# A change to a kernel

A Trainium2 kernel in raw Bass for eight cores. Each change is traced through the code before it is run; then its result is given, and at the end why.

## The inputs

From the reference program:

~~~python
kernel_name = 'mk_seq_postln_d1_jaxref_1024_fc5a3f'
def setup_inputs(seed: int = 0):
    np.random.seed(seed)
    _w = jnp.asarray
    def _L0_attn_setup():
        import jax, jax.numpy as jnp
        import numpy as np
        NUM_HEADS = 16
        key = jax.random.key(seed)
        ks = jax.random.split(key, 9)
        B, L, D = (8, 1024, 1024)
        H, dk, dv = (NUM_HEADS, 64, 64)
        s = 0.02
        return {'x': jax.random.normal(ks[0], (B, L, D), dtype=jnp.float32), 'Wq': jax.random.normal(ks[1], (D, H * dk), dtype=jnp.float32) * s, 'bq': jax.random.normal(ks[2], (H * dk,), dtype=jnp.float32) * s, 'Wk': jax.random.normal(ks[3], (D, H * dk), dtype=jnp.float32) * s, 'bk': jax.random.normal(ks[4], (H * dk,), dtype=jnp.float32) * s, 'Wv': jax.random.normal(ks[5], (D, H * dv), dtype=jnp.float32) * s, 'bv': jax.random.normal(ks[6], (H * dv,), dtype=jnp.float32) * s, 'Wo': jax.random.normal(ks[7], (H * dv, D), dtype=jnp.float32) * s, 'bo': jax.random.normal(ks[8], (D,), dtype=jnp.float32) * s}
    _L0_attn_in = _L0_attn_setup()
    def _L0_ffn_setup():
        import jax, jax.numpy as jnp
        import numpy as np
        EPS = 1e-05
        def _quantize(W):
            gamma = jnp.mean(jnp.abs(W))
            return jnp.clip(jnp.round(W / (gamma + EPS)), -1.0, 1.0)
        key = jax.random.key(seed)
        k_x, k_w1, k_b1, k_w2, k_b2 = jax.random.split(key, 5)
        n_embd = 1024
        d_ff = 4 * n_embd
        B, S = (4, 4096)
        bound1 = 1.0 / np.sqrt(n_embd)
        bound2 = 1.0 / np.sqrt(d_ff)
        x = jax.random.normal(k_x, (B, S, n_embd), dtype=jnp.float32)
        W1 = jax.random.uniform(k_w1, (d_ff, n_embd), jnp.float32, -bound1, bound1)
        b1 = jax.random.uniform(k_b1, (d_ff,), jnp.float32, -bound1, bound1)
        W2 = jax.random.uniform(k_w2, (n_embd, d_ff), jnp.float32, -bound2, bound2)
        b2 = jax.random.uniform(k_b2, (n_embd,), jnp.float32, -bound2, bound2)
        return {'x': x, 'W1': W1, 'b1': b1, 'W2': W2, 'b2': b2}
    _L0_ffn_in = _L0_ffn_setup()
    _d = {
        "L0_attn_x": _L0_attn_in["x"],
        "L0_attn_Wq": _L0_attn_in["Wq"],
        "L0_attn_bq": _L0_attn_in["bq"],
        "L0_attn_Wk": _L0_attn_in["Wk"],
        "L0_attn_bk": _L0_attn_in["bk"],
        "L0_attn_Wv": _L0_attn_in["Wv"],
        "L0_attn_bv": _L0_attn_in["bv"],
        "L0_attn_Wo": _L0_attn_in["Wo"],
        "L0_attn_bo": _L0_attn_in["bo"],
        "L0_ffn_W1": _L0_ffn_in["W1"],
        "L0_ffn_b1": _L0_ffn_in["b1"],
        "L0_ffn_W2": _L0_ffn_in["W2"],
        "L0_ffn_b2": _L0_ffn_in["b2"],
    }
    _x0 = _d["L0_attn_x"]
    _d["L0_attn_x"] = jax.random.normal(jax.random.fold_in(jax.random.key(seed), 1), (2, 8192, 1024), dtype=_x0.dtype)
    del _x0
    return _d
~~~

## The kernel

This version passes the check below. Parts that the changes do not touch are left out, as marked.

~~~python
import numpy as np
import concourse.bass as bass
import concourse.mybir as mybir
from concourse.bass_utils import run_bass_kernel_spmd
from contextlib import ExitStack
F32 = mybir.dt.float32
BF16 = mybir.dt.bfloat16
AF = mybir.ActivationFunctionType
ALU = mybir.AluOpType
AX = mybir.AxisListType
AP = bass.AP
NB = 4
NP = 8
STEPS = 64
HSTEPS = NP * STEPS
TOTAL = NB * HSTEPS
DRAIN = 3
PTR = 8
QR = 3
WR = 6
CR = 3
OR = 4
THR_LAG = 30
O_AT = 25
SOFT_SCALE = float(2.0 ** -10)
LN_EPS = 1e-5
QN = 4096 * 1024
RECS = 8
X_LAG = 30
NORM_LAG = 3
EARLY = 2
LN_GAP = 13
def slots_of(group):
    return 64 if group[0] == "f2" else 16
def ffn_groups(h, first=0):
    return ([("o", h, t) for t in range(first, 4)] + [("f1", h, i) for i in range(16)]
            + [("f2", h, i) for i in range(4)])
PRO = ([("k", 0, m) for m in range(4)] + [("q", 0, 0)] + [("v", 0, f) for f in range(4)])
HEADS = [[("q", 0, m) for m in range(1, 4)] + [("k", h, m) for h in range(1, 4) for m in range(4)]
         + [("v", h, f) for h in range(1, 4) for f in range(4)]
         + [("q", h, m) for h in range(1, 4) for m in range(4)]] + [ffn_groups(h) for h in range(3)]
HEADS[NB - 1] += [("o", NB - 1, t) for t in range(EARLY)]
ATT = [g for head in HEADS for g in head]
TAIL = ffn_groups(NB - 1, EARLY)
GROUPS = PRO + ATT + TAIL
GIDX = {g: i for i, g in enumerate(GROUPS)}
NPRO, NATT = len(PRO), len(PRO) + len(ATT)
def value_units(s):
    out = []
    for p in ((s - 3) // STEPS - 1, (s - 3) // STEPS):
        r = s - STEPS * p
        if not (0 <= p < NB * NP and 5 <= r <= STEPS + 2):
            continue
        if r < 7:
            out += [(p, 0, r - 5), (p, 1, r - 5)]
        else:
            g, second = (r - 3) // 2, (r - 3) % 2
            out.append((p, g, (g + 1 + second) % 2))
    return out
def value_count(p, g):
    return 2 * (32 * p + g) + 2 + (g == 0)
def is_switch(group, k):
    return k % 8 == 4 if group[0] == "f2" else k == 8
def plan():
    at = {}
    for h in range(NB):
        need = sum(slots_of(g) for g in HEADS[h])
        first = HSTEPS * h + (O_AT if h else 1)
        rate = need / (HSTEPS - (O_AT + LN_GAP + 8 if h else 16)) + 0.03
        s, credit, free = first, 0.0, 0
        for g in HEADS[h]:
            G, n = GIDX[g], slots_of(g)
            if g == ("f1", h - 1, 0):
                free = max(free, s + LN_GAP)
            if g == ("o", NB - 1, 0):
                free = max(free, at[GIDX["f2", NB - 2, 1]][-1] + X_LAG)
            at[G] = []
            while len(at[G]) < n:
                r = s % STEPS
                top = 0 if r in (5, 6) else 3 if r in (3, 4) else 2
                credit = min(credit + rate, 4.0)
                k = 0
                while s >= free and k < top and credit >= 1 and len(at[G]) < n:
                    if len(at[G]) == n - 1 and r in (1, 2, 3):
                        break
                    if k > 0 and is_switch(g, len(at[G])):
                        break
                    at[G].append(s)
                    k += 1
                    credit -= 1
                if len(at[G]) == n:
                    free = s + 2
                s += 1
        assert s <= HSTEPS * (h + 1) - 1, (h, s)
    return at
FILL_AT = plan()
FILL = [0] * (TOTAL + DRAIN)
for steps in FILL_AT.values():
    for one in steps:
        FILL[one] += 1
ENDS = {FILL_AT[G][-1]: G for G in range(NPRO, NATT)}
def bank(G):
    if G < NPRO:
        return G % 3, G - 3
    if G < NATT:
        return 0, (G - 1 if G > NPRO else 6)
    i = G - NATT
    return i % 3, (G - 3 if i >= 3 else G - 1 if i == 0 else -1)
def side_plan():
    ends = set(ENDS)
    norm, prep = {}, {}
    def is_free(s, long):
        return not (s in norm or s in ends or s - 1 in ends or s + 1 in ends or long and s + 2 in ends
                    or s % STEPS in (1, 2, 3) or long and s % STEPS == 0)
    for p in range(NB * NP - 1):
        s = STEPS * (p + 1) + 4
        for k in range(RECS + 2):
            while not is_free(s, False):
                s += 1
            norm[s] = (p, k)
            s += 1
    s = 6
    for i in range(128):
        while not is_free(s, i >= 64) or i >= 64 and s + 1 in norm:
            s += 1
        prep[s] = i
        s += 4 if i < 64 else 6
    return norm, prep
NORM, PREP = side_plan()
NORMED = {p: s for s, (p, k) in NORM.items() if k == RECS + 1}
assert all(NORMED[NP * h - 1] < HSTEPS * h + O_AT for h in range(1, NB))
THR_AT = {s: i // 32 for s, i in PREP.items() if i in (31, 63)}
QUANT_AT = {i - 64: s for s, i in PREP.items() if i >= 64}
def chunk_group(c):
    h, i = c // 48, c % 48
    if i < 16:
        return GIDX["f1", h, i], True
    return GIDX["f2", h, (i - 16) // 8], (i - 16) % 8 == 7
def chunk_inc(c):
    return sum(1 for k in range(c + 1) if not chunk_group(k)[1])
CHUNK_INC = [chunk_inc(c) for c in range(48 * NB)]
STAGED = [g for g in PRO + ATT if g[0] == "q" or (g[0] in "kv" and g[1] >= 1)]
SIDX = {g: i for i, g in enumerate(STAGED)}
def staged_count(n, ring):
    return sum(32 if STAGED[k][0] == "q" else 16 for k in range(n + 1) if k % ring == n % ring)
SR = 3
KV_AT = 22
def build_nc():
    nc = bass.Bass("TRN2", target_bir_lowering=False)
    def dram(name, shape, dtype=F32, kind="ExternalInput"):
        return nc.dram_tensor(name, shape, dtype, kind=kind)
    xh = dram("x", [2048, 1024])
    xth = dram("xT", [NB, 128, 4096])
    wh = {k: dram(n, [128, 8192]) for k, n in (("q", "Wq"), ("k", "Wk"), ("v", "Wv"), ("o", "Wo"))}
    bqh, bkh, boh, b2h = (dram(n, [1024]) for n in ("bq", "bk", "bo", "b2"))
    bvh, b1h = dram("bv", [128, 8]), dram("b1", [128, 32])
    w1h, w2h = dram("W1", [16, 128, 2048]), dram("W2", [16, 128, 2048])
    yh = dram("y", [2048, 1024], kind="ExternalOutput")
    wq1h = dram("wq1", [16, 128, 2048], BF16, "Internal")
    wq2h = dram("wq2", [16, 128, 2048], BF16, "Internal")
    qsh = dram("qs", [NB, 64, 8192], BF16, "Internal")
    ksh = dram("ks", [NB, 128, 4096], BF16, "Internal")
    vsh = dram("vs", [NB, 128, 4096], BF16, "Internal")
    gscrh = dram("gscr", [256], F32, "Internal")
    off = [16512]
    def alloc(name, shape, dtype):
        at = off[0]
        nbytes = shape[-1] * (2 if dtype == BF16 else 4)
        off[0] = at + ((nbytes + 31) // 32) * 32
        assert off[0] <= 229344, f"sbuf overflow at {name}: {off[0]}"
        return nc.alloc_sbuf_tensor_at(name, shape, dtype, offset=at)
    K = alloc("K", [128, 4096], BF16)
    V = alloc("V", [128, 8192], BF16)
    Q = alloc("Q", [128, QR * 1024], BF16)
    PT = alloc("PT", [128, PTR * 1024], BF16)
# ... lines 176 to 199 left out
    W = {"k": alloc("Wk_sb", [128, 8192], BF16), "v": alloc("Wv_sb", [128, 8192], BF16)}
# ... lines 201 to 213 left out
    with ExitStack() as es:
        E = es.enter_context
        psS = E(nc.psum_tensor("psS", [128, 2048], F32))
        psO = E(nc.psum_tensor("psO", [128, 1024], F32))
        psF = E(nc.psum_tensor("psF", [128, 1024], F32))
        def sem(name):
            return E(nc.semaphore(name))
# ... lines 221 to 234 left out
        pS, pV, pF, pW, pX = sem("pS"), sem("pV"), sem("pF"), sem("pW"), sem("pX")
        aExp = sem("aExp")
        vInit, vEv, vO, vRec, vMul = sem("vInit"), sem("vEv"), sem("vO"), sem("vRec"), sem("vMul")
# ... lines 238 to 241 left out
        def out_banks(G):
            i = bank(G)[0]
            if i == 0:
                return psF[:, 0:512], psF[:, 512:1024]
            at = (i - 1) * 1024
            return psS[:, at:at + 512], psS[:, at + 512:at + 1024]
        @blk.gpsimd
        def _(e):
            def load_xt(h):
                e.dma_start(xT[h % 3][:, :], AP(xth, h * 524288, [[4096, 128], [1, 4096]])
                            ).then_inc(sXT[h % 3], 16)
            def load_w(k):
                e.dma_start(W[k][:, :], wh[k].ap()[:, :]).then_inc(sW[k], 16)
# ... lines 255 to 261 left out
            def load_x1(h, t):
                if h > 0:
                    e.wait_ge(sY[t], 16 * h)
                e.dma_start(x1[:, t * 1024:t * 1024 + 1024],
                            AP(xh, (h * 512 + t * 128) * 1024, [[1024, 128], [1, 1024]])).then_inc(sX1[t], 16)
            def add_bo(h, t):
                e.wait_ge(sX1[t], 16 * (h + 1))
                e.tensor_tensor(x1[:, t * 1024:t * 1024 + 1024], x1[:, t * 1024:t * 1024 + 1024],
                                bo_bc[:, :], ALU.add).then_inc(gBo, 1)
            def add_b2(h, t):
                e.wait_ge(vLn1, 4 * h + t + 1)
                e.tensor_tensor(x1[:, t * 1024:t * 1024 + 1024], x1[:, t * 1024:t * 1024 + 1024],
                                b2_bc[:, :], ALU.add).then_inc(gB2, 1)
            def inverse_std(t, n):
                inverse[0] += 1
                e.wait_ge(vMv, inverse[0])
                if inverse[0] > 1:
                    e.wait_ge(gRstd, inverse[0] - 1)
                e.tensor_scalar(vareps[:, 0:n], AP(mv, 2 * t + 1, [[8, 128], [2, n]]), LN_EPS, None, ALU.add
                                ).then_inc(gVar, 1)
                e.wait_ge(gVar, inverse[0])
                e.tensor_tensor(rstd[:, t:t + n], vareps[:, 0:n], mhalf[:, 0:n], ALU.pow).then_inc(gRstd, 1)
# ... lines 284 to 286 left out
            for s in range(TOTAL):
# ... lines 288 to 291 left out
                if s in ENDS:
                    kind, h, i = GROUPS[ENDS[s]]
                    if (kind, h, i) == ("q", 0, 3):
                        e.wait_ge(pF, ENDS[s] + 1)
                        load_xt(3)
                    if kind == "v" and 4 * (h - 1) + i < 8:
                        m = 4 * (h - 1) + i
                        if m == 0:
                            e.wait_ge(pF, GIDX["k", 3, 3] + 1)
                        e.dma_start(Wo[:, m * 1024:m * 1024 + 1024],
                                    AP(wh["o"], m * 1024, [[8192, 128], [1, 1024]])).then_inc(sW["o"], 16)
# ... lines 303 to 319 left out
        def _(e):
# ... lines 321 to 340 left out
            def load_q(p):
                h, j = p // NP, p % NP
                n = SIDX["q", h, j // 2]
                e.wait_ge(sStg[n % SR], staged_count(n, SR))
                if p >= QR:
                    e.wait_ge(pS, STEPS * (p - QR + 1))
                for par in range(2):
                    e.dma_start(Q[64 * par:64 * par + 64, (p % QR) * 1024:(p % QR) * 1024 + 1024],
                                AP(qsh, h * 524288 + j * 1024, [[8192, 64], [1, 1024]])).then_inc(sQ[p % QR], 16)
            def load_kv(h, m):
                p = NP * h - 1
                if m == 0:
                    for kind in "kv":
                        for i in range(4):
                            n = SIDX[kind, h, i]
                            e.wait_ge(sStg[n % SR], staged_count(n, SR))
                e.wait_ge(pS, STEPS * p + 16 * m + 16)
                e.dma_start(K[:, m * 1024:m * 1024 + 1024],
                            AP(ksh, h * 524288 + m * 1024, [[4096, 128], [1, 1024]])).then_inc(sK[m], 16)
                e.wait_ge(pV, value_count(p, 8 * m + 7))
                for j in (2 * m, 2 * m + 1):
                    e.dma_start(AP(V, j * 1024, [[8192, 128], [128, 8], [1, 64]]),
                                AP(vsh, h * 524288 + j * 64, [[4096, 128], [512, 8], [1, 64]])).then_inc(sV[m], 16)
            def load_chunk(c):
                if c >= WR:
# ... lines 366 to 368 left out
                    else:
                        e.wait_ge(pW, CHUNK_INC[c - WR])
                else:
                    e.wait_ge(pF, GIDX["q", 3, 3] + 1)
                i = c % 48
                if i < 16:
                    e.dma_start(ring[c % WR][:, :], AP(wq1h, i * 262144, [[2048, 128], [1, 2048]])
                                ).then_inc(sRing[c % WR], 16)
                else:
                    e.dma_start(ring[c % WR][:, :], AP(wq2h, (i % 16) * 262144, [[2048, 128], [1, 2048]])
                                ).then_inc(sRing[c % WR], 16)
            def prep_load(i):
                if i >= CR:
                    e.wait_ge(vPrep, i - CR + 1)
                src = w1h if i % 64 < 32 else w2h
                e.dma_start(Wch[:, (i % CR) * 1024:(i % CR) * 1024 + 1024],
                            AP(src, (i % 32 // 2) * 262144 + (i % 2) * 1024, [[2048, 128], [1, 1024]])
                            ).then_inc(sWch[i % CR], 16)
            def prep_store(i):
                e.wait_ge(vPrep, i + 1)
                dst = wq1h if i % 64 < 32 else wq2h
                e.dma_start(AP(dst, (i % 32 // 2) * 262144 + (i % 2) * 1024, [[2048, 128], [1, 1024]]),
                            qout[:, (i % OR) * 1024:(i % OR) * 1024 + 1024]).then_inc(sQw[i % OR], 16)
            def store_sum(w):
                e.wait_ge(vGacc, w + 1)
                e.dma_start(AP(gscrh, 128 * w, [[1, 128], [1, 1]]), gacc[:, w:w + 1]).then_inc(sGs, 16)
            def load_sum(w):
                e.wait_ge(sGs, 16 * (w + 1))
                e.dma_start(grow[:, :], AP(gscrh, 128 * w, [[0, 128], [1, 128]])).then_inc(sGr, 16)
            def transpose_x1(h, t):
                e.wait_ge(vX1bf, 4 * h + t + 1)
                e.dma_start_transpose(AP(x1T, t * 128, [[4096, 128], [512, 8], [1, 128]]),
                                      x1bf[t % 2][:, :]).then_inc(sX1T[t % 2], 16)
            def store_y(h, t):
                e.wait_ge(vY, 4 * h + t + 1)
                e.dma_start(AP(yh, (h * 512 + t * 128) * 1024, [[1024, 128], [1, 1024]]),
                            x1[:, t * 1024:t * 1024 + 1024]).then_inc(sY[t], 16)
            store_stage(GIDX["q", 0, 0])
            load_q(0)
            load_q(1)
# ... lines 409 to 411 left out
            for i in range(CR):
                prep_load(i)
            chunk = 0
            for s in range(TOTAL):
                if s in ENDS:
                    G = ENDS[s]
                    kind, h, i = GROUPS[G]
                    if (kind, h, i) in SIDX:
                        store_stage(G)
                    if kind == "o":
                        transpose_x1(h, i)
                    if kind == "f2" and i % 2 == 1:
                        store_y(h, i - 1)
                        store_y(h, i)
                if s in PREP:
                    i = PREP[s]
                    if i + CR < 128:
                        prep_load(i + CR)
                    if i >= 64:
                        prep_store(i)
                if s in THR_AT:
                    store_sum(THR_AT[s])
                if s - THR_LAG // 2 in THR_AT:
                    load_sum(THR_AT[s - THR_LAG // 2])
                if s % STEPS == 20 and 2 <= s // STEPS + 1 < NB * NP:
                    load_q(s // STEPS + 1)
                if (s - KV_AT) % 16 == 0 and KV_AT <= (s + STEPS) % HSTEPS < KV_AT + STEPS:
                    h = (s + STEPS) // HSTEPS
                    if 1 <= h < NB:
                        load_kv(h, ((s + STEPS) % HSTEPS - KV_AT) // 16)
                while chunk < 48 * NB:
                    if chunk >= WR:
                        G, ends = chunk_group(chunk - WR)
                        if G >= NATT:
                            break
                        i = (chunk - WR) % 48
                        last = FILL_AT[G][15 if i < 16 else (i - 16) % 8 * 8 + 7]
                    else:
                        last = ENDS_OF["q", 3, 3]
                    if max(last, QUANT_AT[2 * chunk + 1] if chunk < 32 else 0) > s:
                        break
                    for n in (2 * chunk, 2 * chunk + 1) if chunk < 32 else ():
                        e.wait_ge(sQw[n % OR], 16 * (n // OR + 1))
                    load_chunk(chunk)
                    chunk += 1
            for t in range(EARLY, 4):
                transpose_x1(NB - 1, t)
            while chunk < 48 * NB:
                load_chunk(chunk)
                chunk += 1
            for t in range(4):
                store_y(NB - 1, t)
            for t in range(4):
                e.wait_ge(sY[t], 16 * NB)
        @blk.tensor
        def _(e):
            def group_wait(G, second):
                prev = bank(G)[1]
                if prev >= 0:
                    e.wait_ge(vEv, 2 * prev + 1 + second)
            def proj_operands(G, tile, kc, lo, hi):
                kind, h, i = GROUPS[G]
                w, x = W[kind], xT[h % 3]
                if kind == "v":
                    at = kc * 1024 + (2 * i + tile) * 128
                    return w[lo:hi, at:at + 128], x[lo:hi, kc * 512:kc * 512 + 512]
                at = kc * 1024 + tile * 512
                return x[lo:hi, kc * 512 + i * 128:kc * 512 + i * 128 + 128], w[lo:hi, at:at + 512]
            def out_operands(G, tile, m, lo, hi):
                t, at = GROUPS[G][2], m * 1024 + tile * 512
                return A2[lo:hi, m * 512 + t * 128:m * 512 + t * 128 + 128], Wo[lo:hi, at:at + 512]
            def ffn1_operands(G, tile, kc, lo, hi):
                _, h, i = GROUPS[G]
                at = tile * 1024 + kc * 128
                return ring[(48 * h + i) % WR][lo:hi, at:at + 128], x1T[lo:hi, kc * 512:kc * 512 + 512]
            def ffn2_operands(G, tile, oc, lo, hi):
                _, h, i = GROUPS[G]
                c = 48 * h + 16 + 8 * i + oc // 4
                at = oc * 512 + (i // 2 * 2 + tile) * 128
                return hT[lo:hi, at:at + 128], ring[c % WR][lo:hi, (oc % 4) * 512:(oc % 4) * 512 + 512]
            OPERANDS = {"k": proj_operands, "q": proj_operands, "v": proj_operands, "o": out_operands,
                        "f1": ffn1_operands, "f2": ffn2_operands}
            def group_inputs(G):
                kind, h, i = GROUPS[G]
                if kind in "kqv" and (i == 0 or G == NPRO):
                    e.wait_ge(sXT[h % 3], 16 * (h // 3 + 1))
                    e.wait_ge(sW[kind], 16)
                if kind == "o":
                    if i == 0:
                        e.wait_ge(sW["o"], 16 * 8)
                    e.wait_ge(vMul, 2 * (NP * h + 2 * i + 2))
                if kind == "f1":
                    if i == 0:
                        e.wait_ge(sX1T[0], 32 * (h + 1))
                        e.wait_ge(sX1T[1], 32 * (h + 1))
                    c = 48 * h + i
                    e.wait_ge(sRing[c % WR], 16 * (c // WR + 1))
                if kind == "f2" and i == 0:
                    e.wait_ge(vEv, 2 * G)
            def chunk_input(G, oc):
                _, h, i = GROUPS[G]
                c = 48 * h + 16 + 8 * i + oc // 4
                e.wait_ge(sRing[c % WR], 16 * (c // WR + 1))
            switches = [0]
            def filler_slots(G):
                kind = GROUPS[G][0]
                n = slots_of(GROUPS[G])
                X, Y = out_banks(G)
                def one(tile, kc, upper, out):
                    lo = 64 * upper
                    st, mv_ = OPERANDS[kind](G, tile, kc, lo, lo + 64)
                    first = k == 0
                    return e.matmul(out, st, mv_, start=first, stop=(k == n - 1), tile_position=(lo, 0))
                group_inputs(G)
                for k in range(n):
                    if kind == "f2":
                        c, u = k // 8, k % 8
                        kc, side = 4 * c + u % 4, (u // 4 + c) % 2
                        if u == 0:
                            chunk_input(G, kc)
                    else:
                        kc, side = k % 8, k // 8
                    if side == 0:
                        if k == 0:
                            group_wait(G, 0)
                        mm = one(0, kc, 0, X)
                        if k == 0:
                            group_wait(G, 1)
                        last = one(1, kc, 1, Y)
                    else:
                        mm = one(0, kc, 1, X)
                        last = one(1, kc, 0, Y)
                    if is_switch(GROUPS[G], k):
                        mm._wait_ge(pX, switches[0])
                    if k == n - 1:
                        last.then_inc(pF, 1)
                    elif is_switch(GROUPS[G], k + 1):
                        switches[0] += 1
                        last.then_inc(pX, 1)
                    elif kind == "f2" and k % 8 == 7:
                        last.then_inc(pW, 1)
                    yield
            def whole_group(G):
                kind = GROUPS[G][0]
                n = slots_of(GROUPS[G]) // 2
                X, Y = out_banks(G)
                group_inputs(G)
                for kc in range(n):
                    if kind == "f2" and kc % 4 == 0:
                        chunk_input(G, kc)
                    for tile, out in enumerate((X, Y)):
                        if kc == 0:
                            group_wait(G, tile)
                        st, mv_ = OPERANDS[kind](G, tile, kc, 0, 128)
                        mm = e.matmul(out, st, mv_, start=(kc == 0), stop=(kc == n - 1))
                    if kc == n - 1:
                        mm.then_inc(pF, 1)
                    elif kind == "f2" and kc % 4 == 3:
                        mm.then_inc(pW, 1)
            def filler():
                for G in range(NPRO, NATT):
                    yield from filler_slots(G)
            def scores(s):
                p, r = s // STEPS, s % STEPS
                h, g, half = p // NP, r // 2, r % 2
                if r == 0:
                    e.wait_ge(sQ[p % QR], 32 * (p // QR + 1))
                if p % NP == 0 and h >= 1 and r % 16 == 0:
                    e.wait_ge(sK[r // 16], 16 * h)
                if s == 0:
                    e.wait_ge(vEv, 2 * NPRO)
                at, q = (s % 2) * 1024, (p % QR) * 1024 + half * 512
                mm = e.matmul(psS[:, at:at + 512], K[0:64, g * 128:g * 128 + 128], Q[0:64, q:q + 512],
                              start=True, stop=True, tile_position=(0, 0))
                if s >= 2:
                    mm._wait_ge(aExp, s - 1)
                e.matmul(psS[:, at + 512:at + 1024], K[64:128, g * 128:g * 128 + 128], Q[64:128, q:q + 512],
                         start=True, stop=True, tile_position=(64, 0)).then_inc(pS, 1)
            side_now, done_units = [0], [0]
            def values(p, g, side):
                h, m, fb = p // NP, g // 8, g % 8
                if g == 0 and side == 0:
                    if p >= 1:
                        e.wait_ge(vO, p)
                if p % NP == 0 and h >= 1 and fb == 0:
                    e.wait_ge(sV[m], 32 * h)
                if p == NB * NP - 1 and g >= 30:
                    e.wait_ge(aExp, STEPS * p + 2 * g + 2)
                swapped = side != side_now[0]
                side_now[0] = side
                def one(half, odd, upper):
                    lo = 64 * upper
                    v = ((2 * m + odd) * 8 + fb) * 128
                    at = ((2 * g + half) % PTR) * 1024 + odd * 512
                    return e.matmul(psO[:, half * 512:half * 512 + 512],
                                    V[lo:lo + 64, v:v + 128], PT[lo:lo + 64, at:at + 512], start=(g == 0 and side == 0 and odd == 0),
                                    stop=(g == 31 and side == 1 and odd == 1), tile_position=(lo, 0))
                for odd in range(2):
                    mm = one(0, odd, side)
                    if odd == 0 and swapped:
                        mm._wait_ge(pV, done_units[0])
                    last = one(1, odd, 1 - side)
                last.then_inc(pV, 1)
                done_units[0] += 1
            for G in range(NPRO):
                whole_group(G)
            fill = filler()
            for s in range(TOTAL + DRAIN):
                if s < TOTAL:
                    scores(s)
                for _ in range(FILL[s]):
                    next(fill)
                for p, g, side in value_units(s):
                    values(p, g, side)
            for _ in fill:
                pass
            for G in range(NATT, len(GROUPS)):
                whole_group(G)
        @blk.scalar
        def _(e):
            e.wait_ge(vInit, 1)
            e.activation(warm[0:1, 8:16], warm[0:1, 0:8], AF.Exp)
            for s in range(TOTAL):
                if s >= PTR and s % 2 == 0:
                    e.wait_ge(pV, value_count((s - PTR) // STEPS, (s - PTR) % STEPS // 2))
                e.activation(PT[:, (s % PTR) * 1024:(s % PTR) * 1024 + 1024],
                             psS[:, (s % 2) * 1024:(s % 2) * 1024 + 1024], AF.Exp, scale=SOFT_SCALE
                             )._wait_ge(pS, s + 1).then_inc(aExp, 1)
        @blk.vector
        def _(e):
            own = [0]
            def done(ins):
                own[0] += 1
                ins.then_inc(vOwn, 1)
                e.wait_ge(vOwn, own[0])
            e.memset(warm[0:1, 0:8], 0.0).then_inc(vInit, 1)
            e.memset(AP(V, 64, [[8192, 128], [128, 64], [1, 64]]), 1.0)
            def evacuate(G):
                kind, h, i = GROUPS[G]
                X, Y = out_banks(G)
                e.wait_ge(pF, G + 1)
                for tile, ps in enumerate((X, Y)):
                    if kind in "kqv":
                        n, at = SIDX.get((kind, h, i)), i * 1024 + tile * 512
                        if n is None:
                            dst = (K[:, at:at + 512] if kind == "k" else
                                   AP(V, (2 * i + tile) * 128, [[8192, 128], [1024, 8], [1, 64]]))
                        else:
                            if n >= SR and tile == 0:
                                e.wait_ge(sStg[n % SR], staged_count(n - SR, SR))
                            dst = stg[:, (n % SR) * 1024 + tile * 512:(n % SR) * 1024 + tile * 512 + 512]
                        if kind == "v":
                            ins = e.tensor_scalar(dst, ps, bvc[:, 2 * i + tile:2 * i + tile + 1], None, ALU.add)
                        else:
                            bias = bk_bc if kind == "k" else bq_bc
                            ins = e.tensor_tensor(dst, ps, bias[:, tile * 512:tile * 512 + 512], ALU.add)
                    elif kind == "o":
                        if tile == 0:
                            e.wait_ge(gBo, 4 * h + i + 1)
                        at = i * 1024 + tile * 512
                        ins = e.tensor_tensor(x1[:, at:at + 512], ps, x1[:, at:at + 512], ALU.add)
                    elif kind == "f1":
                        oc = 2 * i + tile
                        ins = e.tensor_scalar(hT[:, oc * 512:oc * 512 + 512], ps, b1c[:, oc:oc + 1], 0.0,
                                              ALU.add, ALU.max)
                    else:
                        t = i // 2 * 2 + tile
                        if i % 2 == 0:
                            e.wait_ge(gB2, 4 * h + t + 1)
                        at = t * 1024 + (i % 2) * 512
                        ins = e.tensor_tensor(x1[:, at:at + 512], ps, x1[:, at:at + 512], ALU.add)
                    ins.then_inc(vEv, 1)
                if kind == "o":
                    half_moments(G, i, 0)
                    half_moments(G, i, 1)
                    moments((i,))
                if kind == "f2":
                    half_moments(G, i // 2 * 2, i % 2)
                    half_moments(G, i // 2 * 2 + 1, i % 2)
                    if i % 2 == 1:
                        moments((i - 1, i))
            def half_moments(G, t, half):
                e.wait_ge(vEv, 2 * G + 1 + (half if GROUPS[G][0] == "o" else t % 2))
                if half == 0 and moved[0] > 0:
                    e.wait_ge(vMv, moved[0])
                at = t * 1024 + half * 512
                e.bn_stats(stats[:, t * 12 + half * 6:t * 12 + half * 6 + 6], x1[:, at:at + 512]).then_inc(vSt, 1)
                halves[0] += 1
            def moments(tiles):
                e.wait_ge(vSt, halves[0])
                for t in tiles:
                    ins = e.bn_aggr(mv[:, 2 * t:2 * t + 2], stats[:, t * 12:t * 12 + 12])
                ins.then_inc(vMv, 1)
                moved[0] += 1
                e.wait_ge(vMv, moved[0])
            moved, halves, normed = [0], [0], [0]
            def norm1(h, t):
                normed[0] += 1
                e.wait_ge(gRstd, normed[0])
                k = 2 * h + t // 2
                if k >= 1:
                    e.wait_ge(sX1T[t % 2], 16 * k)
                x = x1[:, t * 1024:t * 1024 + 1024]
                e.tensor_scalar(x1bf[t % 2][:, :], x, mv[:, 2 * t:2 * t + 1], rstd[:, t:t + 1],
                                ALU.subtract, ALU.mult).then_inc(vX1bf, 1)
                e.wait_ge(vX1bf, 4 * h + t + 1)
                e.tensor_scalar(x, x, mv[:, 2 * t:2 * t + 1], rstd[:, t:t + 1],
                                ALU.subtract, ALU.mult).then_inc(vLn1, 1)
            def norm2(h, t):
                if t % 2 == 0:
                    normed[0] += 1
                e.wait_ge(gRstd, normed[0])
                x = x1[:, t * 1024:t * 1024 + 1024]
                e.tensor_scalar(x, x, mv[:, 2 * t:2 * t + 1], rstd[:, t:t + 1],
                                ALU.subtract, ALU.mult).then_inc(vY, 1)
            def normalize(G):
                kind, h, i = GROUPS[G]
                if kind == "o":
                    norm1(h, i)
                elif kind == "f2" and i % 2 == 1:
                    norm2(h, i - 1)
                    norm2(h, i)
# ... lines 734 to 752 left out
            def threshold(w):
                e.wait_ge(sGr, 16 * (w + 1))
                done(e.reduce_sum(gsum[:, w:w + 1], grow[:, :], AX.X))
                c1, c2 = 0.5 / QN, 0.5 * LN_EPS
                e.tensor_scalar(thr[:, 2 * w:2 * w + 1], gsum[:, w:w + 1], c1, c2, ALU.mult, ALU.add)
                done(e.tensor_scalar(thr[:, 2 * w + 1:2 * w + 2], gsum[:, w:w + 1], -c1, -c2, ALU.mult, ALU.add))
            def take_sums(p):
                e.wait_ge(pV, STEPS * (p + 1))
                if p >= 1:
                    e.wait_ge(vMul, 2 * p)
                e.tensor_copy(o_sb[:, 0:512], psO[:, 0:512])
                e.tensor_copy(o_sb[:, 512:1024], psO[:, 512:1024]).then_inc(vO, 1)
            def invert(p, k):
                if k == 0:
                    e.wait_ge(vO, p + 1)
                c = k * (1024 // RECS)
                e.reciprocal(rec[:, c:c + 1024 // RECS], o_sb[64:128, c:c + 1024 // RECS]).then_inc(vRec, 1)
            def divide(p, par):
                if par == 0:
                    e.wait_ge(vRec, RECS * (p + 1))
                e.tensor_tensor(AP(A2, par * 64 * 4096 + (p % NP) * 64, [[4096, 64], [512, 8], [1, 64]]),
                                AP(o_sb, par, [[1024, 64], [2, 8], [16, 64]]),
                                AP(rec, par, [[1024, 64], [2, 8], [16, 64]]), ALU.mult).then_inc(vMul, 1)
            def normalize_queries(p, k):
                if k < RECS:
                    invert(p, k)
                else:
                    divide(p, k - RECS)
            e.wait_ge(sBias, 4 * 16)
            for G in range(NPRO):
                evacuate(G)
            thr_due = {}
            for s in range(TOTAL + 2):
                p, r = s // STEPS - 1, s % STEPS
                if s in ENDS:
                    evacuate(ENDS[s])
                if s - NORM_LAG in ENDS:
                    normalize(ENDS[s - NORM_LAG])
                if r == 2 and p >= 0:
                    take_sums(p)
                if s in NORM:
                    normalize_queries(*NORM[s])
                if s in PREP:
                    prepare(PREP[s])
                    if s in THR_AT:
                        thr_due[s + THR_LAG] = THR_AT[s]
                if s in thr_due:
                    threshold(thr_due[s])
            p = NB * NP - 1
            take_sums(p)
            for G in ENDS.values():
                if FILL_AT[G][-1] + NORM_LAG >= TOTAL + 2:
                    normalize(G)
            for k in range(RECS + 2):
                normalize_queries(p, k)
            for G in range(NATT, len(GROUPS)):
                evacuate(G)
                normalize(G)
    return nc
ENDS_OF = {GROUPS[G]: s for s, G in ENDS.items()}
def kernel(L0_attn_x, L0_attn_Wq, L0_attn_bq, L0_attn_Wk, L0_attn_bk,
           L0_attn_Wv, L0_attn_bv, L0_attn_Wo, L0_attn_bo,
           L0_ffn_W1, L0_ffn_b1, L0_ffn_W2, L0_ffn_b2):
    def f32(a):
        return np.ascontiguousarray(np.asarray(a, dtype=np.float32))
    def rows(w):
        return f32(f32(w).reshape(8, 128, 1024).transpose(1, 0, 2).reshape(128, 8192))
    x = f32(L0_attn_x).reshape(16384, 1024)
    com = dict(
        Wq=rows(L0_attn_Wq), Wk=rows(L0_attn_Wk), Wv=rows(L0_attn_Wv), Wo=rows(L0_attn_Wo),
        bq=f32(L0_attn_bq), bk=f32(L0_attn_bk), bo=f32(L0_attn_bo), b2=f32(L0_ffn_b2),
        bv=f32(f32(L0_attn_bv).reshape(8, 128).T), b1=f32(f32(L0_ffn_b1).reshape(32, 128).T),
# ... lines 825 to 829 left out
    for c in range(8):
        xc = x[c * 2048:(c + 1) * 2048]
        xt = xc.reshape(NB, 64, 8, 8, 128).transpose(0, 4, 3, 2, 1).reshape(NB, 128, 4096)
        in_maps.append(dict(com, x=f32(xc), xT=f32(xt)))
    res = run_bass_kernel_spmd(nc, in_maps, core_ids=list(range(8)))
    out = np.concatenate([np.asarray(r["y"], np.float32) for r in res.results], axis=0)
    return out.reshape(2, 8192, 1024)
~~~

## The check

Each version is built for the chip and then run in the instruction-level simulator with its race detector on. The run must end, and the outputs must be finite and agree with the reference within bounds. A version can fail by a data race, a semaphore race, a deadlock, NaN or inf, wrong values, a read of memory that it has not written, or a refusal by the build. The simulator fills memory that was never written with NaN and refuses most reads of bytes that still belong to an earlier tile. The race detector takes semaphore waits and drains, with what follows from them, as order. Queue order serves between TensorE's matmuls and transposes, except in the row-tile case below; on another engine it does not order a compute instruction's write after an earlier compute instruction's read, whatever the distance. It also counts as data races, when nothing orders them, two engines on one PSUM bank and 32-partition quadrant, reads included; two matmuls from different row tiles of one tiling mode into one bank and quadrant; and two Pool instructions in which different Q7 cores both read or both write the same 16 partitions, the cores being counted from each operand's start partition. A wait on an engine's compute instruction covers its earlier compute instructions. Most reads of SBUF or PSUM bytes last written under another tensor's name are refused, padding included.

## Change 1, to the kernel above

~~~diff
--- before.py
+++ after.py
@@ -15,13 +15,13 @@
 HSTEPS = NP * STEPS
 TOTAL = NB * HSTEPS
 DRAIN = 3
-PTR = 8
+PTR = 12
 QR = 3
 WR = 6
 CR = 3
 OR = 4
 THR_LAG = 30
-O_AT = 25
+O_AT = 28
 SOFT_SCALE = float(2.0 ** -10)
 LN_EPS = 1e-5
 QN = 4096 * 1024
@@ -30,75 +30,89 @@
 NORM_LAG = 3
 EARLY = 2
 LN_GAP = 13
+RATE = 3.22
+EXP_SLOTS = 4.2
+PAUSE = 8
 def slots_of(group):
     return 64 if group[0] == "f2" else 16
 def ffn_groups(h, first=0):
     return ([("o", h, t) for t in range(first, 4)] + [("f1", h, i) for i in range(16)]
             + [("f2", h, i) for i in range(4)])
 PRO = ([("k", 0, m) for m in range(4)] + [("q", 0, 0)] + [("v", 0, f) for f in range(4)])
-HEADS = [[("q", 0, m) for m in range(1, 4)] + [("k", h, m) for h in range(1, 4) for m in range(4)]
-         + [("v", h, f) for h in range(1, 4) for f in range(4)]
-         + [("q", h, m) for h in range(1, 4) for m in range(4)]] + [ffn_groups(h) for h in range(3)]
-HEADS[NB - 1] += [("o", NB - 1, t) for t in range(EARLY)]
-ATT = [g for head in HEADS for g in head]
+ATT = ([("q", 0, m) for m in range(1, 4)] + [("k", h, m) for h in range(1, 4) for m in range(4)]
+       + [("v", h, f) for h in range(1, 4) for f in range(4)]
+       + [("q", h, m) for h in range(1, 4) for m in range(4)]
+       + [g for h in range(3) for g in ffn_groups(h)] + [("o", NB - 1, t) for t in range(EARLY)])
 TAIL = ffn_groups(NB - 1, EARLY)
 GROUPS = PRO + ATT + TAIL
 GIDX = {g: i for i, g in enumerate(GROUPS)}
 NPRO, NATT = len(PRO), len(PRO) + len(ATT)
-def value_units(s):
-    out = []
-    for p in ((s - 3) // STEPS - 1, (s - 3) // STEPS):
-        r = s - STEPS * p
-        if not (0 <= p < NB * NP and 5 <= r <= STEPS + 2):
-            continue
-        if r < 7:
-            out += [(p, 0, r - 5), (p, 1, r - 5)]
-        else:
-            g, second = (r - 3) // 2, (r - 3) % 2
-            out.append((p, g, (g + 1 + second) % 2))
-    return out
+UNITS = [(p, g, (b + i) % 2, odd) for p in range(NB * NP) for b in range(16) for i in range(2)
+         for g in (2 * b, 2 * b + 1) for odd in range(2)]
 def value_count(p, g):
-    return 2 * (32 * p + g) + 2 + (g == 0)
+    return 64 * p + 4 * (g // 2) + 3 + g % 2
 def is_switch(group, k):
     return k % 8 == 4 if group[0] == "f2" else k == 8
 def plan():
-    at = {}
-    for h in range(NB):
-        need = sum(slots_of(g) for g in HEADS[h])
-        first = HSTEPS * h + (O_AT if h else 1)
-        rate = need / (HSTEPS - (O_AT + LN_GAP + 8 if h else 16)) + 0.03
-        s, credit, free = first, 0.0, 0
-        for g in HEADS[h]:
-            G, n = GIDX[g], slots_of(g)
-            if g == ("f1", h - 1, 0):
-                free = max(free, s + LN_GAP)
-            if g == ("o", NB - 1, 0):
-                free = max(free, at[GIDX["f2", NB - 2, 1]][-1] + X_LAG)
-            at[G] = []
-            while len(at[G]) < n:
-                r = s % STEPS
-                top = 0 if r in (5, 6) else 3 if r in (3, 4) else 2
-                credit = min(credit + rate, 4.0)
-                k = 0
-                while s >= free and k < top and credit >= 1 and len(at[G]) < n:
-                    if len(at[G]) == n - 1 and r in (1, 2, 3):
-                        break
-                    if k > 0 and is_switch(g, len(at[G])):
-                        break
-                    at[G].append(s)
-                    k += 1
-                    credit -= 1
-                if len(at[G]) == n:
-                    free = s + 2
-                s += 1
-        assert s <= HSTEPS * (h + 1) - 1, (h, s)
-    return at
-FILL_AT = plan()
-FILL = [0] * (TOTAL + DRAIN)
-for steps in FILL_AT.values():
-    for one in steps:
-        FILL[one] += 1
+    due, after = [0.0] * len(UNITS), TOTAL + 2.0
+    for u in reversed(range(len(UNITS))):
+        p, g, _, _ = UNITS[u]
+        due[u] = min(STEPS * p + 2 * g + PTR - 2 + 0.67, after)
+        after = due[u] - (2.3 if u % 128 == 0 else 0.34)
+    rows, at, sums = [], {}, {}
+    clock, last_exp, exp_before = 0.0, 0.0, 0.0
+    u, value_free = 0, 0.0
+    G, k, filler_free, filler_step = NPRO, 0, 0.0, 1
+    credit = 0.0
+    for s in range(TOTAL + DRAIN):
+        row, kind = [], ""
+        if s < TOTAL:
+            clock = max(clock, exp_before + 0.5) + 1
+            exp_before, last_exp = last_exp, max(last_exp, clock + 1.2) + EXP_SLOTS
+            credit = min(credit + RATE, 4.5)
+        else:
+            credit = 99.0
+        while credit >= 1:
+            value = (u < len(UNITS) and s >= STEPS * UNITS[u][0] + 2 * UNITS[u][1] + 3 and clock >= value_free
+                     and not (kind == "value" and u % 8 == 4))
+            fill = s < TOTAL and G < NATT and s >= filler_step and clock >= filler_free
+            if fill:
+                switch = is_switch(GROUPS[G], k)
+                if kind == "fill" and switch:
+                    fill = False
+                if k == slots_of(GROUPS[G]) - 1 and (clock < value_free or u % 128 > 120):
+                    fill = False
+            if value and (not fill or due[u] <= s + len(row) / 3):
+                row.append(UNITS[u])
+                kind = "value"
+                u += 1
+                if u % 128 == 0:
+                    value_free = clock + 1 + PAUSE
+                    sums[u // 128 - 1] = s
+            elif fill:
+                row.append(G)
+                kind = "fill"
+                at.setdefault(G, []).append(s)
+                k += 1
+                if k == slots_of(GROUPS[G]):
+                    G, k, filler_free = G + 1, 0, clock + 1 + PAUSE
+                    name, h, i = GROUPS[G]
+                    if name == "o":
+                        filler_step = HSTEPS * h + STEPS * (2 * i + 2) + O_AT
+                        if h > 0:
+                            filler_step = max(filler_step, at[GIDX["f2", h - 1, i // 2 * 2 + 1]][-1] + X_LAG)
+                    if (name, i) == ("f1", 0):
+                        filler_step = s + LN_GAP
+            else:
+                break
+            clock += 1
+            credit -= 1
+        rows.append(row)
+    assert u == len(UNITS) and G == NATT, (u, G, k)
+    return rows, at, sums
+SLOTS, FILL_AT, SUMS_AT = plan()
 ENDS = {FILL_AT[G][-1]: G for G in range(NPRO, NATT)}
+SUMS_TAKEN = {s: p for p, s in SUMS_AT.items()}
 def bank(G):
     if G < NPRO:
         return G % 3, G - 3
@@ -107,13 +121,13 @@
     i = G - NATT
     return i % 3, (G - 3 if i >= 3 else G - 1 if i == 0 else -1)
 def side_plan():
-    ends = set(ENDS)
+    ends, taken = set(ENDS), set(SUMS_AT.values())
     norm, prep = {}, {}
     def is_free(s, long):
-        return not (s in norm or s in ends or s - 1 in ends or s + 1 in ends or long and s + 2 in ends
-                    or s % STEPS in (1, 2, 3) or long and s % STEPS == 0)
+        near = (s - 1, s, s + 1, s + 2) if long else (s - 1, s, s + 1)
+        return not (s in norm or any(n in ends or n in taken for n in near))
     for p in range(NB * NP - 1):
-        s = STEPS * (p + 1) + 4
+        s = SUMS_AT[p] + 2
         for k in range(RECS + 2):
             while not is_free(s, False):
                 s += 1
@@ -128,7 +142,7 @@
     return norm, prep
 NORM, PREP = side_plan()
 NORMED = {p: s for s, (p, k) in NORM.items() if k == RECS + 1}
-assert all(NORMED[NP * h - 1] < HSTEPS * h + O_AT for h in range(1, NB))
+assert all(NORMED[NP * h + 2 * t + 1] < FILL_AT[GIDX["o", h, t]][0] for _, h, t in ATT if _ == "o")
 THR_AT = {s: i // 32 for s, i in PREP.items() if i in (31, 63)}
 QUANT_AT = {i - 64: s for s, i in PREP.items() if i >= 64}
 def chunk_group(c):
@@ -144,7 +158,7 @@
 def staged_count(n, ring):
     return sum(32 if STAGED[k][0] == "q" else 16 for k in range(n + 1) if k % ring == n % ring)
 SR = 3
-KV_AT = 22
+KV_AT = 26
 def build_nc():
     nc = bass.Bass("TRN2", target_bir_lowering=False)
     def dram(name, shape, dtype=F32, kind="ExternalInput"):
@@ -588,41 +602,39 @@
                 e.matmul(psS[:, at + 512:at + 1024], K[64:128, g * 128:g * 128 + 128], Q[64:128, q:q + 512],
                          start=True, stop=True, tile_position=(64, 0)).then_inc(pS, 1)
             side_now, done_units = [0], [0]
-            def values(p, g, side):
-                h, m, fb = p // NP, g // 8, g % 8
-                if g == 0 and side == 0:
-                    if p >= 1:
-                        e.wait_ge(vO, p)
-                if p % NP == 0 and h >= 1 and fb == 0:
+            def values(s, p, g, side, odd):
+                h, m, fb, first = p // NP, g // 8, g % 8, side == g // 2 % 2
+                if g == 0 and first and odd == 0 and p >= 1:
+                    e.wait_ge(vO, p)
+                if p % NP == 0 and h >= 1 and fb == 0 and first and odd == 0:
                     e.wait_ge(sV[m], 32 * h)
-                if p == NB * NP - 1 and g >= 30:
+                if s >= TOTAL:
                     e.wait_ge(aExp, STEPS * p + 2 * g + 2)
-                swapped = side != side_now[0]
-                side_now[0] = side
-                def one(half, odd, upper):
-                    lo = 64 * upper
-                    v = ((2 * m + odd) * 8 + fb) * 128
-                    at = ((2 * g + half) % PTR) * 1024 + odd * 512
-                    return e.matmul(psO[:, half * 512:half * 512 + 512],
-                                    V[lo:lo + 64, v:v + 128], PT[lo:lo + 64, at:at + 512], start=(g == 0 and side == 0 and odd == 0),
-                                    stop=(g == 31 and side == 1 and odd == 1), tile_position=(lo, 0))
-                for odd in range(2):
-                    mm = one(0, odd, side)
-                    if odd == 0 and swapped:
-                        mm._wait_ge(pV, done_units[0])
-                    last = one(1, odd, 1 - side)
-                last.then_inc(pV, 1)
-                done_units[0] += 1
+                v = ((2 * m + odd) * 8 + fb) * 128
+                def one(half, upper):
+                    lo, at = 64 * upper, ((STEPS * p + 2 * g + half) % PTR) * 1024 + odd * 512
+                    return e.matmul(psO[:, half * 512:half * 512 + 512], V[lo:lo + 64, v:v + 128],
+                                    PT[lo:lo + 64, at:at + 512], start=(g == 0 and first and odd == 0),
+                                    stop=(g == 31 and not first and odd == 1), tile_position=(lo, 0))
+                mm = one(0, side)
+                if side != side_now[0]:
+                    mm._wait_ge(pV, done_units[0])
+                    side_now[0] = side
+                last = one(1, 1 - side)
+                if odd == 1:
+                    last.then_inc(pV, 1)
+                    done_units[0] += 1
             for G in range(NPRO):
                 whole_group(G)
             fill = filler()
             for s in range(TOTAL + DRAIN):
                 if s < TOTAL:
                     scores(s)
-                for _ in range(FILL[s]):
-                    next(fill)
-                for p, g, side in value_units(s):
-                    values(p, g, side)
+                for slot in SLOTS[s]:
+                    if slot in FILL_AT:
+                        next(fill)
+                    else:
+                        values(s, *slot)
             for _ in fill:
                 pass
             for G in range(NATT, len(GROUPS)):
@@ -783,13 +795,12 @@
                 evacuate(G)
             thr_due = {}
             for s in range(TOTAL + 2):
-                p, r = s // STEPS - 1, s % STEPS
                 if s in ENDS:
                     evacuate(ENDS[s])
                 if s - NORM_LAG in ENDS:
                     normalize(ENDS[s - NORM_LAG])
-                if r == 2 and p >= 0:
-                    take_sums(p)
+                if s in SUMS_TAKEN and SUMS_TAKEN[s] < NB * NP - 1:
+                    take_sums(SUMS_TAKEN[s])
                 if s in NORM:
                     normalize_queries(*NORM[s])
                 if s in PREP:
~~~

### Trace

1. The hunks in order.
- Constants: `PTR` 8 to 12 (PT grows), `O_AT` 25 to 28, new `RATE`, `EXP_SLOTS`, `PAUSE`.
- `HEADS` is folded into `ATT`; `UNITS` is new and `value_count` has a new formula; `plan` emits rows that mix value units and filler slots, and records `SUMS_AT`.
- `side_plan` follows `SUMS_AT`; the assert on A2 becomes one per "o" group; `KV_AT` is 22 to 26.
- `values` is split by `odd` (psO, PT, V, pV, vO, sV, aExp). The tensor loop walks `SLOTS`. The vector loop takes sums at `SUMS_TAKEN`.

2. Unit order and pV. For b=0, `UNITS` gives side 0: g0 odd 0, g0 odd 1, g1 odd 0, g1 odd 1; then side 1 the same. That is 16*2*2*2 = 128 units per pair and 64 increments, because `if odd == 1` guards `last.then_inc(pV, 1)`. Both sides of g=0 are complete at 3, of g=1 at 4. `value_count(p, g) = 64*p + 4*(g//2) + 3 + g%2` gives 3 and 4. For g=31 it gives 64, which agrees with `STEPS * (p + 1)` in `take_sums`.

3. Do row tiles meet in one psO bank? On side 0, half 0 uses rows 0-63 and half 1 rows 64-127; side 1 swaps them. Block b ends on side (b+1)%2, and block b+1 starts on it. Pair end: b=15, i=1 is side 0, and the next pair starts on side 0. Each swap therefore falls at u%8==4, where the previous unit had odd==1. `mm._wait_ge(pV, done_units[0])` then covers every earlier matmul, and the one for the other bank is queued behind it. Ordered.

4. Start flags. The first unit of a pair has g=0, side 0, `first` true, odd 0: both banks start once. `stop` is on g=31, side 0, not first (31//2%2 = 1), odd 1, the last unit. The clearing matmul in each bank precedes all others of the pair, as the Trainium skill's PSUM page requires of an accumulation group.

5. PT slots. The exp of step s writes s%12; values read `(STEPS * p + 2 * g + half) % PTR`. 64 is not a multiple of 12, and both sides now use the absolute step. Exp step 64 writes slot 4; values p=1, g=0, half 0 read 64%12 = 4. Before s=64 is written, the wait is value_count(0, 26) = 55, both sides of the reader of steps 52 and 53. Step 65 reuses 53 under the same wait.

6. Is exp finished before a value reads PT? `plan` demands s >= 64p+2g+3, and `scores(s)` waits aExp s-1 >= 64p+2g+2, both halves. At s >= TOTAL the explicit wait serves. The last units wait aExp 2048, which also frees psS for the tail groups that have no previous bank.

7. Can scalar and tensor lock? Scores of row s need exp s-2, which needs values of steps down to s-14. A value for x=64p+2g must be issued by row x+13. Due is at most x+10.67 and is checked against `s + len(row) / 3`. For g=2b the second side follows g=2b+1's first side, available at x+5. At a pair boundary the preceding unit is due 2.3 earlier, and the pause of 9 clocks is about two steps at 4.2 per step. The margin of about three rows holds.

8. psO reuse. `e.wait_ge(vO, p)` stands before the first unit of pair p. The vector takes sums at the row in which the last unit is issued. Could a filler end land between and need evacuation first? `clock < value_free or u % 128 > 120` forbids it near the boundary. Within one row, evacuation waits directly for PE only through pF, and the next pair or group begins at least 8 clocks later, so no cycle.

9. `take_sums(p)` also waits vMul 2p. NORM of p-1 starts at SUMS+2 and takes ten free steps, while pairs are about 64 steps apart. Emitted earlier in the vector program.

10. A2. Slot budget: 3.22-2 = 1.22 fillers per step; 624 projection slots end near step 511. Then "o" of head 0 runs at about 512-565; divide of p=8 comes after its sums near 580, behind the vector's evacuation of o(0,0). For o(1,3), the earliest step is 512+512+28 = 1052; sums of p=15 come by about 1032, ten norm steps end near 1043, so the assert holds. `wait_ge(vMul, 2 * (NP * h + 2 * i + 2))` orders the data in any case.

11. Sync program order. Could `load_q` wait on a stage stored later? q(1,0) is the 28th filler group, ending near 367; its load is at 468. `load_kv(1, 0)` is at 474, after all v groups. Its pV wait is 64p+16m+16, due by row 64p+16m+24.67, before KV_AT=26. K part m=3 loads at 522, needed at 560. All orders hold.

12. Quantised chunks. Prep items of the second half run from about 300 at some 7.5 steps each, ending near 780. f1 begins near 580 and needs chunk i at 13-step intervals; f2's chunk 31 is used near 890. Loads precede uses.

13. Does `plan` finish? Fillers total 624+1728+32 = 2384, about 1954 steps at 1.22. Head 2's o(2,3) starts at 1564 or later, f1 near 1585, f2 ends near 2005, and 32 slots more land near 2035. That is tight below 2048, and `assert ... G == NATT` would stop a miss. At the end, row 2049 gives g=31 on the first side, stops at the switch, and row 2050 gives the last four; DRAIN=3 suffices.

14. Space. PT grows by 4*1024*2 = 8192 bytes per partition. The allocations are mostly in the left-out lines, and overlays are suggested by waits such as the one on k(3,3) before Wo. The total cannot be formed, so this stays an open risk.

15. Left-out Pool lines (load_x1, add_bo triggers) cannot be checked against o groups that may now begin a little before the head boundary, at about 1500. The visible `X_LAG` term in `plan` now covers every head above 0.

16. Weighing. No printed race, count or start flag fails. The riskiest new access is the PT rewrite with a ring of 12, closed by `e.wait_ge(pV, value_count((s - PTR) // STEPS, ...))`. The remaining risks are the SBUF total and the planner's assert. The forecast is a pass.

Verdict before the run: it passes the check (chance of passing: 73 in 100).

### Result

The version deadlocked.

~~~text
DeadlockException: Deadlock detected!
simulate(): machine quiescent with 7 timeline(s) still parked — deadlock:
  Core 0: DVE waits for PE, PE waits for SP, SP waits for DVE.
  Core 0: DVE is stuck at I-24003 (EventSemaphore, just before kernel.py:694): pF (Sem150) is 69 and must be >= 70. PE I-9359 (Matmult, kernel.py:538) would add 1, but comes 105 instructions after I-9254, where PE is stuck; 74 more instructions would add to it.
  Core 0: PE is stuck at I-9254 (EventSemaphore, just before kernel.py:538): sRing0 (Sem123) is 80 and must be >= 96. SP I-1033 (DMACopy, kernel.py:392) would add 16, but comes 9 instructions after I-1024, where SP is stuck; 26 more instructions would add to it.
  Core 0: SP is stuck at I-1024 (EventSemaphore, just before kernel.py:418): vY (Sem163) is 0 and must be >= 1. DVE I-24021 (TensorScalarPtr, kernel.py:737) would add 1, but comes 18 instructions after I-24003, where DVE is stuck; 15 more instructions would add to it.
  Core 0: PL is stuck at I-151 (EventSemaphore, just before kernel.py:294): vMv (Sem164) is 4 and must be >= 5. DVE I-24012 (BNStatsAggregate, kernel.py:715) would add 1, but comes 9 instructions after I-24003, where DVE is stuck; 19 more instructions would add to it.
  Core 0: ACT is stuck at I-21223 (Activation, kernel.py:649): pS (Sem148) is 876 and must be >= 877. PE I-9260 (Matmult, kernel.py:602) would add 1, but comes 6 instructions after I-9254, where PE is stuck; 1171 more instructions would add to it.
~~~

## Trying a fix

PE needs `sRing0` at 96, chunk 30 (`c // WR + 1` = 6), in group 69, f2(0,1). DVE waits in `evacuate(69)` for `pF` 70. SP already stands at the `store_y` of that group's end, waiting for `vY`, nine instructions before the load. A chunk below 32 is loaded only from `QUANT_AT[2 * chunk + 1]` on, here prep item 125. The new `plan` lets f1 start near 580 and end f2(0,1) near 890. The second half of `side_plan`, six steps apart and pushed on by ends, sums and norm steps, gives about two items per 13 steps and has item 125 after that end. Items 125 and 127 must precede their chunks' first use. A spacing of 4 allows about three per 13 and keeps the new filler schedule, item 64's step and every guard.

~~~diff
--- before.py
+++ after.py
@@ -139,5 +139,5 @@
             s += 1
         prep[s] = i
-        s += 4 if i < 64 else 6
+        s += 4
     return norm, prep
 NORM, PREP = side_plan()
~~~

Items 65 to 127 can only move earlier. From about 370, some eleven fit into 64 steps beside the norm run, so item 127 should land near 750, before chunk 31's use near 880. Four items still span 16 steps for the `OR` ring, and item 96 stays beyond `THR_LAG`. The rest is risk in the left-out `prepare` and a later fault hidden until now; a pass is likelier. Chance of passing: 80 in 100.

The patched version passed the check.

The run confirms that a spacing of 4 from item 65 on ends the deadlock; it does not give the steps of items 125 and 127, and the patched version was not run on a chip. The patch cures the fault and keeps the whole change, giving up only the wider spacing. "must precede their chunks' first use" is stricter than needed. "about two items per 13 steps" holds only between norm runs; with each run of ten norm steps counted in, the rate is lower, and only that lower rate puts item 125 after the end of f2(0,1). No assert compares `QUANT_AT` with `FILL_AT`; one beside `CHUNK_INC` would catch a later re-plan.

## Why change 1 failed

The rule comes from the printed loops. A quantised chunk's last prep item must come before every wait, on SP or DVE, that needs PE work standing after the chunk's first use. Here that work is the end of the group which reads the chunk; the `pV` wait in `take_sums` could be such a wait too. SP runs `store_y` before its chunk loop, and DVE runs `evacuate(ENDS[s])` before `prepare`, so moving the store alone would leave the cycle: DVE would still wait for PE, PE for the load on SP, and SP for the prep item on DVE.

Before the change, the old planner held the "o" groups of head 0 to step 537 (512+25), and chunk use came after them. The new `filler_step` for o(0,0) is 156, so they follow the projections at once.

A chip would hang too: the Trainium skill's hang page lists unsatisfiable semaphore waits as a cause. Not run there.

The trace in hindsight. Step 12 went wrong. It visited the right place and assumed "some 7.5 steps each, ending near 780". Its use times were good: chunk 31 near 890 fits pS standing at 876 with chunk 30 due.

The quantisation times were never run through `side_plan`. Each item skips steps near `ends` and `taken`, and all ten `norm` steps per pair; items from 64 on also skip steps where `s + 1 in norm`. With an end about every 13 steps and a norm run every 64, a rough count gives just under 6 steps per early item and between 8 and 9 per late one. That puts item 64 near 380 rather than 300, and item 125 around 900. Running the loop by hand, or in Python, would have shown the collision.

"Loads precede uses" also skipped the order inside one step. Step 8's "no cycle" covered only sums and evacuation. Step 16 omitted this margin from its remaining risks.

To carry over. When a change re-plans when fillers consume data that a separately planned side job produces, compute both schedules for every item. Check that no wait placed ahead of the item's production or load, on the queues that carry them, needs work that stands after the item's first use. Where an item is produced only after its first use is due, look at every wait in between.
